# A change to a kernel

A Trainium2 kernel in Tile for eight cores. Each change is traced through the code before it is run; then its result is given, and at the end why.

## The inputs

From the reference program:

~~~python
kernel_name = 'mk_prb_d1_jaxref_r4_a8c214'
_drawn_inputs = setup_float32
def setup_float32(seed: int=0):
    np.random.seed(seed)
    _w = jnp.asarray
    def _L0_attn_setup():
        import jax, jax.numpy as jnp
        import numpy as np
        LAMBDA_0 = 1.0
        EPS = 1e-06
        key = jax.random.key(0)
        ks = jax.random.split(key, 5)
        B, T, D, H = (4, 512, 256, 128)
        x = jax.random.normal(ks[0], (B, T, D), dtype=jnp.float32)
        Wq = jax.random.normal(ks[1], (H, D), dtype=jnp.float32) * D ** (-0.5)
        Wk = jax.random.normal(ks[2], (H, D), dtype=jnp.float32) * D ** (-0.5)
        Wv = jax.random.normal(ks[3], (H, D), dtype=jnp.float32) * D ** (-0.5)
        Wo = jax.random.normal(ks[4], (D, H), dtype=jnp.float32) * H ** (-0.5)
        bq = jnp.zeros((H,), jnp.float32)
        bk = jnp.zeros((H,), jnp.float32)
        bv = jnp.zeros((H,), jnp.float32)
        bo = jnp.zeros((D,), jnp.float32)
        return {'x': x, 'Wq': Wq, 'bq': bq, 'Wk': Wk, 'bk': bk, 'Wv': Wv, 'bv': bv, 'Wo': Wo, 'bo': bo}
    _L0_attn_in = _L0_attn_setup()
    def _L0_ffn_setup():
        import jax, jax.numpy as jnp
        import numpy as np
        IN_DIM = 256
        OUT_DIM = 256
        NUM_EXPERTS = 8
        TOP_K = 2
        key = jax.random.key(0)
        ks = jax.random.split(key, 5)
        s = 1.0 / np.sqrt(IN_DIM)
        x = jax.random.normal(ks[0], (4, 512, IN_DIM), dtype=jnp.float32)
        Wg = jax.random.uniform(ks[1], (IN_DIM, NUM_EXPERTS), jnp.float32, -s, s)
        bg = jnp.zeros((NUM_EXPERTS,), jnp.float32)
        We = jax.random.uniform(ks[2], (NUM_EXPERTS, OUT_DIM, IN_DIM), jnp.float32, -s, s)
        be = jax.random.uniform(ks[3], (NUM_EXPERTS, OUT_DIM), jnp.float32, -s, s)
        return {'x': x, 'Wg': Wg, 'bg': bg, 'We': We, 'be': be}
    _L0_ffn_in = _L0_ffn_setup()
    _d = {'L0_attn_x': _L0_attn_in['x'], 'L0_attn_Wq': _L0_attn_in['Wq'], 'L0_attn_bq': _L0_attn_in['bq'], 'L0_attn_Wk': _L0_attn_in['Wk'], 'L0_attn_bk': _L0_attn_in['bk'], 'L0_attn_Wv': _L0_attn_in['Wv'], 'L0_attn_bv': _L0_attn_in['bv'], 'L0_attn_Wo': _L0_attn_in['Wo'], 'L0_attn_bo': _L0_attn_in['bo'], 'L0_ffn_Wg': _L0_ffn_in['Wg'], 'L0_ffn_bg': _L0_ffn_in['bg'], 'L0_ffn_We': _L0_ffn_in['We'], 'L0_ffn_be': _L0_ffn_in['be']}
    _x0 = _d['L0_attn_x']
    _d['L0_attn_x'] = jax.random.normal(jax.random.fold_in(jax.random.key(0), 1), (4, 2048, 256), dtype=_x0.dtype)
    del _x0
    return _d
def setup_float32(seed=0):
    import zlib
    import numpy as np
    out = dict(_drawn_inputs(seed))
    spreads = {'L0_attn_bq': (0.0, 0.1),
     'L0_attn_bk': (0.0, 0.1),
     'L0_attn_bv': (0.0, 0.1),
     'L0_attn_bo': (0.0, 2.0),
     'L0_ffn_bg': (0.0, 2.0)}
    factors = {'L0_ffn_Wg': 8.0, 'L0_ffn_We': 8.0, 'L0_ffn_be': 191.986}
    for name, (base, spread) in spreads.items():
        noise = np.random.default_rng([zlib.crc32(name.encode()), seed]).standard_normal(out[name].shape)
        drawn = base * np.exp(spread * noise) if base else spread * noise
        out[name] = jnp.asarray(drawn.astype(out[name].dtype))
    for name, factor in factors.items():
        out[name] = (out[name] * factor).astype(out[name].dtype)
    return out
def setup_inputs():
    return {k: jnp.asarray(v).astype(jnp.bfloat16) for k, v in setup_float32(0).items()}
~~~

## The kernel

This version passes the check below. Lines that stand in the diff are not repeated here, as marked.

~~~python
from concourse import mybir, bass
from concourse.libnrt import PhysicalAddress
from concourse.masks import make_identity, make_upper_triangular
from concourse.replica_groups import logical_to_physical_core_id, get_dma_mask_from_physical
import numpy as np
BF = mybir.dt.bfloat16
FH = mybir.dt.float16
F32 = mybir.dt.float32
U32 = mybir.dt.uint32
AL = mybir.AluOpType
AF = mybir.ActivationFunctionType
AX = mybir.AxisListType
E = mybir.EngineType
NT = 8
NPIECE = 4
NS_STEPS = 7
# ... lines 17 to 22 stand in the diff
    k = np.arange(K)
    lam = (a + b) / 2 + (b - a) / 2 * np.cos(np.pi * (2 * k + 1) / (2 * K))
    order, rem = [], list(lam)
    gx = np.linspace(a, b, 400)
    cur = np.ones(400)
    while rem:
        best = min(rem, key=lambda l: np.max(np.abs(cur * (1 - gx / l))))
        rem.remove(best)
        order.append(best)
        cur = cur * (1 - gx / best)
    return [float(np.float16(v)) for v in order]
def ns_schedule(b):
    c = 2.0 / (1.0 + b)
    lo = c
    scs = []
    for _ in range(NS_STEPS):
        lo2 = 1 - (1 - lo) ** 2
        sc = 2.0 / (lo2 + 1.0)
        scs.append(sc)
        lo = lo2 * sc
    return c, scs
def kernel(tc, ins, outs):
    nc = tc.nc
    V, A, G, T = nc.vector, nc.scalar, nc.gpsimd, nc.tensor
    out = outs[0]
# ... lines 48 to 54 stand in the diff
        coef.append(w / g_)
        w *= -1.0 / g_
    c_ns, scs = ns_schedule(S_MAX)
    X0 = 512.0
    from contextlib import ExitStack
    with ExitStack() as es:
        P = es.enter_context(tc.sbuf_pool(name="sb", bufs=1))
        PN = es.enter_context(tc.psum_pool(name="pn", bufs=4))
        PW = es.enter_context(tc.psum_pool(name="pw", bufs=4))
        def sb(shape, dt, name):
            return P.tile(shape, dt, name=name)
        def pn(name, dt=F32, n=512):
            return PN.tile([128, n], dt, name=name, tag="n")
        def pw(name, dt=F32, n=512):
            return PW.tile([128, n], dt, name=name, tag="w")
        recv = sb([128, 8, NT, 256], BF, "recv")
        srecv = sb([128, 128], FH, "srecv")
        mrecv = sb([128, 256], BF, "mrecv")
        osb = sb([128, NT, 256], BF, "osb")
# ... lines 74 to 198 stand in the diff
                rank = arm.logical % 8
                pr = arm.logical ^ 1
                d = PhysicalAddress.from_phys(logical_to_physical_core_id(pr, arm.node_id_4), node_id=arm.node_id_4)
                mask = get_dma_mask_from_physical(arm.pa.phys, d.phys)
# ... lines 203 to 340 stand in the diff
            V.max(mx[:, n, :], lg[:, n, :])
            V.max_index(mi[:, n, :], mx[:, n, :], lg[:, n, :])
        mif = sb([128, NT, 2], F32, "mif")
        V.tensor_copy(mif[:], mi[:, :, 0:2])
        sel = sb([128, NT, 8], F32, "sel")
        sel2 = sb([128, NT, 8], F32, "sel2")
        i8 = iota8[:].unsqueeze(1).to_broadcast([128, NT, 8])
        V.tensor_tensor(sel[:], i8, mif[:, :, 0:1].to_broadcast([128, NT, 8]), AL.is_equal)
        V.tensor_tensor(sel2[:], i8, mif[:, :, 1:2].to_broadcast([128, NT, 8]), AL.is_equal)
        V.tensor_tensor(sel[:], sel[:], sel2[:], AL.add)
        V.tensor_tensor(lg[:], lg[:], mx[:, :, 0:1].to_broadcast([128, NT, 8]), AL.subtract)
        ex = sb([128, NT, 8], F32, "ex")
        A.activation(ex[:], lg[:], AF.Exp)
        V.tensor_tensor(ex[:], ex[:], sel[:], AL.mult)
        gs = sb([128, NT], F32, "gs")
        V.tensor_reduce(gs[:], ex[:], AX.X, AL.add)
        V.reciprocal(gs[:], gs[:])
# ... lines 358 to 374 stand in the diff
            for e2 in range(2):
                for c in range(2):
                    for a in range(2):
# ... lines 378 to 394 stand in the diff
            s0 = logical_to_physical_core_id(r, 0)
# ... lines 396 to 410 stand in the diff
                rank = arm.logical % 8
                if rank:
                    d = PhysicalAddress.from_phys(logical_to_physical_core_id(arm.logical - rank, arm.node_id_4), node_id=arm.node_id_4)
                    mask = get_dma_mask_from_physical(arm.pa.phys, d.phys)
                    cc.remote_dma(recv[:, rank, sl], osb[:, sl], remote_sem=cc.sems[2 + p], pid=d.pnc, routing_id=d.rid, dma_engine_mask=mask)
                else:
                    cc.wait_inc(cc.sems[2 + p], tot, acquire=[recv[:, r, sl] for r in range(1, 8)])
                    for r in range(1, 8):
                        (nc.sync if r % 2 else nc.scalar).dma_start(out=outv[r][:, sl], in_=recv[:, r, sl])
~~~

## The check

Each version is built for the chip and then run in the instruction-level simulator with its race detector on. The run must end, and the outputs must be finite and agree with the reference within bounds. A version can fail by a data race, a semaphore race, a deadlock, NaN or inf, wrong values, a read of memory that it has not written, or a refusal by the build. The simulator fills memory that was never written with NaN and refuses most reads of bytes that still belong to an earlier tile. Tile gives a tile its slot at its first write; tiles of one tag take their slots in the order in which the code first writes them, while other ready work may be reordered; a deadlock over slots is found when the kernel is built.

## Change 1, to the kernel above

~~~diff
--- before.py
+++ after.py
@@ -17,6 +17,7 @@
 S_MAX = 1921.0
 CHEB_K = 8
 CHEB_HI = 6.8
+WARM = 20
 def input_shard_spec():
     return {"L0_attn_x": (("core_a", "core_b"), "hbm", None)}
 def cheb_roots(K, a, b):
@@ -48,7 +49,7 @@
     x = ins["L0_attn_x"]
     xv = x[:, :, :].rearrange("b (n p) d -> p (b n) d", p=128)
     outv = out[:, :, :].rearrange("b (h n p) d -> (b h) p n d", h=2, p=128)
-    gT_dram = nc.dram_tensor("gT_scratch", [64, 128], FH)
+    gT_dram = nc.dram_tensor("gT_scratch", [8, NT * 128], FH)
     gam = cheb_roots(CHEB_K, 1.0, CHEB_HI)
     coef, w = [], 1.0
     for g_ in gam:
@@ -74,125 +75,153 @@
         cc = es.enter_context(tc.collective(
             replica_groups=[list(range(8))], shared_outs=[recv[:], srecv[:], mrecv[:]], sems=2 + NPIECE))
         x_sb = sb([128, NT, 256], BF, "x_sb")
+        wnat = sb([128, 3, 256], BF, "wnat")
+        wo = sb([128, 2, 128], BF, "wo")
         for i in range(4):
             (nc.sync if i % 2 == 0 else nc.scalar).dma_start(out=x_sb[:, 2 * i:2 * i + 2, :], in_=xv[:, 2 * i:2 * i + 2, :])
-        wnat = sb([128, 3, 256], BF, "wnat")
         for i, n in enumerate(("k", "q", "v")):
-            nc.sync.dma_start(out=wnat[:, i, :], in_=ins["L0_attn_W" + n][:, :])
-        wo = sb([128, 2, 128], BF, "wo")
-        nc.scalar.dma_start(out=wo[:], in_=ins["L0_attn_Wo"][:, :].rearrange("(a p) h -> p a h", p=128))
-        brow = sb([1, 256], BF, "brow")
-        nc.scalar.dma_start(out=brow[:, 0:128], in_=ins["L0_attn_bk"][:].unsqueeze(0))
-        nc.scalar.dma_start(out=brow[:, 128:256], in_=ins["L0_attn_bq"][:].unsqueeze(0))
+            (nc.scalar if i == 0 else nc.sync).dma_start(out=wnat[:, i, :], in_=ins["L0_attn_W" + n][:, :])
+        brow = sb([1, 2, 128], BF, "brow")
+        nc.scalar.dma_start(out=brow[:, 0, :], in_=ins["L0_attn_bk"][:].unsqueeze(0))
+        nc.sync.dma_start(out=wo[:], in_=ins["L0_attn_Wo"][:, :].rearrange("(a p) h -> p a h", p=128))
+        nc.sync.dma_start(out=brow[:, 1, :], in_=ins["L0_attn_bq"][:].unsqueeze(0))
         bv = sb([128, 1], BF, "bv")
-        nc.scalar.dma_start(out=bv[:], in_=ins["L0_attn_bv"][:].unsqueeze(1))
+        nc.sync.dma_start(out=bv[:], in_=ins["L0_attn_bv"][:].unsqueeze(1))
         wg = sb([128, 2, 8], BF, "wg")
         nc.sync.dma_start(out=wg[:], in_=ins["L0_ffn_Wg"][:, :].rearrange("(a p) e -> p a e", p=128))
         bg = sb([1, 8], BF, "bg")
         nc.sync.dma_start(out=bg[:], in_=ins["L0_ffn_bg"][:].unsqueeze(0))
+        be = sb([8, 256], BF, "be")
+        nc.sync.dma_start(out=be[:], in_=ins["L0_ffn_be"][:, :])
+        bo8 = sb([8, 256], BF, "bo8")
+        nc.sync.dma_start(out=bo8[:], in_=ins["L0_attn_bo"][:].unsqueeze(0).to_broadcast([8, 256]))
         we = sb([128, 8, 2, 256], BF, "we")
         for i in range(2):
             nc.sync.dma_start(out=we[:, 4 * i:4 * i + 4], in_=ins["L0_ffn_We"][4 * i:4 * i + 4, :, :].rearrange("e (a p) i -> p e a i", p=128))
+        warm = sb([128, 512], FH, "warm")
+        V.memset(warm[:], 0.0)
         ident = sb([128, 128], FH, "ident")
         make_identity(nc, ident[:])
+        ones = sb([1, 128], FH, "ones")
+        V.memset(ones[:], 1.0)
         identb = sb([128, 128], BF, "identb")
-        make_identity(nc, identb[:])
+        V.tensor_copy(identb[:], ident[:])
         triu = sb([128, 128], FH, "triu")
         make_upper_triangular(nc, triu[:], val=1.0, diag=True)
-        ones = sb([1, 128], FH, "ones")
-        G.memset(ones[:], 1.0)
-        im2 = sb([128, 128], FH, "im2")
-        G.tensor_scalar(im2[:], ident[:], -2.0, None, AL.mult)
-        ix0 = sb([128, 128], FH, "ix0")
-        G.tensor_scalar(ix0[:], ident[:], X0, None, AL.mult)
-        i1g = sb([128, 128], FH, "i1g")
-        G.tensor_scalar(i1g[:], ident[:], 1.0 - gam[0], None, AL.mult)
-        ig = sb([128, CHEB_K, 128], FH, "ig")
-        iw = sb([128, CHEB_K, 128], FH, "iw")
-        for k in range(CHEB_K):
-            if k:
-                G.tensor_scalar(ig[:, k, :], ident[:], -gam[k], None, AL.mult)
-            G.tensor_scalar(iw[:, k, :], ident[:], coef[k], None, AL.mult)
-        epst = sb([128, 1], F32, "epst")
-        G.memset(epst[:], 1e-5)
-        besel = sb([64, 8, 256], BF, "besel")
-        G.memset(besel[:], 0.0)
-        for n in range(NT):
-            G.dma_start(out=besel[8 * n:8 * n + 8, n, :], in_=ins["L0_ffn_be"][:, :])
-        bo8 = sb([64, 256], BF, "bo8")
-        nc.scalar.dma_start(out=bo8[:], in_=ins["L0_attn_bo"][:].unsqueeze(0).to_broadcast([64, 256]))
-        zero = sb([128, 256], FH, "zero")
-        G.memset(zero[:], 0.0)
         iota8 = sb([128, 8], F32, "iota8")
         G.iota(iota8[:], pattern=[[1, 8]], base=0, channel_multiplier=0, allow_small_or_imprecise_dtypes=True)
+        zero = sb([128, 128], FH, "zero")
+        G.memset(zero[:], 0.0)
+        zb = sb([128, 256], BF, "zb")
+        G.memset(zb[:], 0.0)
+        im2 = sb([128, 128], FH, "im2")
+        ix0 = sb([128, 128], FH, "ix0")
+        i1g = sb([128, 128], FH, "i1g")
+        ig0 = sb([128, 128], FH, "ig0")
+        ig = sb([128, CHEB_K, 128], FH, "ig")
+        for t, f in [(im2[:], -2.0), (ix0[:], X0), (i1g[:], 1.0 - gam[0]), (ig0[:], 1.0 / gam[0])] + [(ig[:, k, :], gam[0] - gam[k]) for k in range(1, CHEB_K - 1)]:
+            A.mul(t, ident[:], f)
         def bc(t, n, m=128):
             return t.unsqueeze(1).to_broadcast([128, n, m])
+        def fl(t):
+            return t.rearrange("p n t -> p (n t)")
+        pwm = pn("pwm")
+        for i in range(WARM):
+            T.matmul(pwm[:], lhsT=warm[:, 0:128], rhs=warm[:], start=True, stop=True)
         st = sb([128, NT, 6], F32, "st")
         mv = sb([128, NT, 2], F32, "mv")
+        rstd = sb([128, NT], F32, "rstd")
+        nmr = sb([128, NT], F32, "nmr")
+        xn = sb([128, NT, 256], FH, "xn")
+        xnT = sb([128, 2, NT, 128], FH, "xnT")
+        wkT = sb([128, 2, 128], FH, "wkT")
+        wqT = sb([128, 2, 128], FH, "wqT")
+        wvoT = sb([128, 2, 256], FH, "wvoT")
+        k_ = sb([128, NT, 128], FH, "k_")
+        q_ = sb([128, NT, 128], FH, "q_")
+        u = sb([128, NT, 128], FH, "u")
+        scr = sb([128, NT, 128], BF, "scr")
+        ss = sb([128, NT], F32, "ss")
+        rn = sb([128, NT], F32, "rn")
+        vws = sb([128, NT, 256], BF, "vws")
+        s_ = sb([128, NT], F32, "s_")
+        psum_s = pn("ps_s")
+        ptk = pw("ptk", BF, 1024)
+        for c in range(2):
+            T.transpose(ptk[:, c * 128:(c + 1) * 128], wnat[:, 0, c * 128:(c + 1) * 128], identb[:])
+        A.copy(fl(wkT[:]), ptk[:, 0:256])
+        for g in range(2):
+            pk = pn("pk")
+            T.matmul(pk[:], lhsT=ones[:], rhs=brow[:, 0:1, :].to_broadcast([1, 4, 128]), start=True, stop=False)
+            for h in range(2):
+                n0 = 4 * g + 2 * h
+                for n in (n0, n0 + 1):
+                    V.bn_stats(st[:, n, :], x_sb[:, n, :])
+                    V.bn_aggr(mv[:, n, :], st[:, n, :])
+                G.tensor_scalar(rstd[:, n0:n0 + 2], mv[:, n0:n0 + 2, 1], 1e-5, -0.5, AL.add, AL.pow)
+                V.scalar_tensor_tensor(nmr[:, n0:n0 + 2], mv[:, n0:n0 + 2, 0], -1.0, rstd[:, n0:n0 + 2], AL.mult, AL.mult)
+                A.activation(xn[:, n0, :], x_sb[:, n0, :], AF.Identity, bias=nmr[:, n0:n0 + 1], scale=rstd[:, n0:n0 + 1])
+                V.tensor_scalar(xn[:, n0 + 1, :], x_sb[:, n0 + 1, :], mv[:, n0 + 1, 0:1], rstd[:, n0 + 1:n0 + 2], AL.subtract, AL.mult)
+                pt = pw("pt", FH, 1024)
+                for i in range(2):
+                    for c in range(2):
+                        T.transpose(pt[:, (c * 2 + i) * 128:(c * 2 + i + 1) * 128], xn[:, n0 + i, c * 128:(c + 1) * 128], ident[:])
+                A.copy(xnT[:, :, n0:n0 + 2, :], pt[:, 0:512].rearrange("p (c n t) -> p c n t", c=2, n=2))
+                for n in (n0, n0 + 1):
+                    for c in range(2):
+                        T.matmul(pk[:, (n % 4) * 128:(n % 4 + 1) * 128], lhsT=xnT[:, c, n, :], rhs=wkT[:, c, :], start=False, stop=(c == 1 and n == 4 * g + 3))
+            sl = slice(4 * g, 4 * g + 4)
+            A.copy(fl(k_[:, sl]), pk[:])
+            V.tensor_tensor(scr[:, sl], k_[:, sl], k_[:, sl], AL.mult)
+            V.tensor_reduce(ss[:, sl], scr[:, sl], AX.X, AL.add)
+            G.tensor_scalar(ss[:, sl], ss[:, sl], 0.5, 1e-6, AL.pow, AL.add)
+            V.reciprocal(rn[:, sl], ss[:, sl])
+            for n in range(4 * g, 4 * g + 4):
+                if n % 2:
+                    A.mul(u[:, n, :], k_[:, n, :], rn[:, n:n + 1])
+                else:
+                    V.tensor_scalar(u[:, n, :], k_[:, n, :], rn[:, n:n + 1], None, AL.mult)
+            for n in range(4 * g, 4 * g + 4):
+                T.matmul(psum_s[:, 0:128], lhsT=u[:, n, :], rhs=u[:, n, :], start=(n == 0), stop=(n == NT - 1))
+        ssum = sb([128, 128], FH, "ssum")
+        V.tensor_copy(ssum[:], psum_s[:, 0:128])
+        for c in range(2):
+            T.transpose(ptk[:, (2 + c) * 128:(3 + c) * 128], wnat[:, 1, c * 128:(c + 1) * 128], identb[:])
+            T.transpose(ptk[:, (4 + c) * 128:(5 + c) * 128], wo[:, c, :], identb[:])
+        A.copy(fl(wqT[:]), ptk[:, 256:512])
+        woT = sb([128, 256], BF, "woT")
+        A.copy(woT[:], ptk[:, 512:768])
+        pl = pw("pl")
         for n in range(NT):
-            V.bn_stats(st[:, n, :], x_sb[:, n, :])
-            V.bn_aggr(mv[:, n, :], st[:, n, :])
-        lnv = sb([128, NT], F32, "lnv")
-        rstd = sb([128, NT], F32, "rstd")
-        A.activation(lnv[:], mv[:, :, 1], AF.Ln, bias=epst[:], scale=1.0)
-        A.activation(rstd[:], lnv[:], AF.Exp, scale=-0.5)
-        xn = sb([128, NT, 256], FH, "xn")
-        for n in range(NT):
-            V.tensor_scalar(xn[:, n, :], x_sb[:, n, :], mv[:, n, 0:1], rstd[:, n:n + 1], AL.subtract, AL.mult)
-        xnT = sb([128, 2, NT, 128], FH, "xnT")
-        for n2 in range(NT // 4):
-            pt = pw("pt", FH, 1024)
-            for i in range(4):
-                for c in range(2):
-                    T.transpose(pt[:, (c * 4 + i) * 128:(c * 4 + i + 1) * 128], xn[:, n2 * 4 + i, c * 128:(c + 1) * 128], ident[:])
-            V.tensor_copy(xnT[:, :, n2 * 4:n2 * 4 + 4, :], pt[:].rearrange("p (c n t) -> p c n t", c=2, n=4))
-        wall = sb([128, 2, 512], FH, "wall")
-        pt = pw("ptw", BF, 1024)
-        for i in range(2):
             for c in range(2):
-                T.transpose(pt[:, (c * 2 + i) * 128:(c * 2 + i + 1) * 128], wnat[:, i, c * 128:(c + 1) * 128], identb[:])
-        A.copy(wall[:, :, 0:256], pt[:, 0:512].rearrange("p (c f) -> p c f", c=2))
-        for a in range(2):
-            T.transpose(pt[:, 512 + a * 128:512 + (a + 1) * 128], wo[:, a, :], identb[:])
-        woT = sb([128, 256], BF, "woT")
-        A.copy(woT[:], pt[:, 512:768])
+                T.matmul(pl[:, n * 8:(n + 1) * 8], lhsT=xnT[:, c, n, :], rhs=wg[:, c, :], start=(n == 0 and c == 0), stop=False)
+            T.matmul(pl[:, n * 8:(n + 1) * 8], lhsT=ones[:], rhs=bg[:], start=False, stop=(n == NT - 1))
+        lg = sb([128, NT, 8], F32, "lg")
+        V.tensor_copy(fl(lg[:]), pl[:, 0:64])
         pvo = pw("pvo")
         for c in range(2):
             T.matmul(pvo[:, c * 256:(c + 1) * 256], lhsT=wnat[:, 2, c * 128:(c + 1) * 128], rhs=woT[:], start=True, stop=True)
-        A.copy(wall[:, :, 256:512], pvo[:].rearrange("p (c f) -> p c f", c=2))
+        A.copy(fl(wvoT[:]), pvo[:])
         pb = pw("pb")
         T.matmul(pb[0:1, 0:256], lhsT=bv[:], rhs=woT[:], start=True, stop=True)
-        ball = sb([1, 512], FH, "ball")
-        A.copy(ball[:, 0:256], brow[:])
-        A.copy(ball[:, 256:512], pb[0:1, 0:256])
-        kq = sb([128, NT, 256], FH, "kq")
-        s_ = sb([128, NT], F32, "s_")
-        ss = sb([128, NT], F32, "ss")
-        scr = sb([128, 2, 128], FH, "scr")
-        vws = sb([128, NT, 256], BF, "vws")
-        for n in range(NT):
-            pp = pw("pp")
-            for c in range(2):
-                T.matmul(pp[:], lhsT=xnT[:, c, n, :], rhs=wall[:, c, :], start=(c == 0), stop=False)
-            T.matmul(pp[:], lhsT=ones[:], rhs=ball[:], start=False, stop=True)
-            A.copy(kq[:, n, :], pp[:, 0:256])
-            A.activation(scr[:, 0, :], kq[:, n, 0:128], AF.Square, accum_out=ss[:, n:n + 1])
-            V.scalar_tensor_tensor(scr[:, 1, :], kq[:, n, 0:128], 1.0, kq[:, n, 128:256], AL.mult, AL.mult, accum_out=s_[:, n:n + 1])
-            V.tensor_scalar(vws[:, n, :], pp[:, 256:512], s_[:, n:n + 1], None, AL.mult)
-        rn = sb([128, NT], F32, "rn")
-        V.tensor_scalar(ss[:], ss[:], 1e-19, None, AL.max)
-        A.activation(ss[:], ss[:], AF.Ln)
-        A.activation(ss[:], ss[:], AF.Exp, scale=0.5)
-        V.tensor_scalar(ss[:], ss[:], 1e-6, None, AL.add)
-        V.reciprocal(rn[:], ss[:])
-        u = sb([128, NT, 128], FH, "u")
-        for n in range(NT):
-            V.tensor_scalar(u[:, n, :], kq[:, n, 0:128], rn[:, n:n + 1], None, AL.mult)
-        psum_s = pn("ps_s")
-        for n in range(NT):
-            T.matmul(psum_s[:, 0:128], lhsT=u[:, n, :], rhs=u[:, n, :], start=(n == 0), stop=(n == NT - 1))
-        ssum = sb([128, 128], FH, "ssum")
-        V.tensor_copy(ssum[:], psum_s[:, 0:128])
+        bvo = sb([1, 256], FH, "bvo")
+        A.copy(bvo[:], pb[0:1, 0:256])
+        for g in range(2):
+            pq = pw("pq")
+            T.matmul(pq[:], lhsT=ones[:], rhs=brow[:, 1:2, :].to_broadcast([1, 4, 128]), start=True, stop=False)
+            for n in range(4 * g, 4 * g + 4):
+                for c in range(2):
+                    T.matmul(pq[:, (n % 4) * 128:(n % 4 + 1) * 128], lhsT=xnT[:, c, n, :], rhs=wqT[:, c, :], start=False, stop=(c == 1 and n == 4 * g + 3))
+            A.copy(fl(q_[:, 4 * g:4 * g + 4]), pq[:])
+        for i in range(4):
+            pv = pw("pv")
+            T.matmul(pv[:], lhsT=ones[:], rhs=bvo[:].unsqueeze(1).to_broadcast([1, 2, 256]), start=True, stop=False)
+            for n in (2 * i, 2 * i + 1):
+                for c in range(2):
+                    T.matmul(pv[:, (n % 2) * 256:(n % 2 + 1) * 256], lhsT=xnT[:, c, n, :], rhs=wvoT[:, c, :], start=False, stop=(c == 1 and n % 2 == 1))
+            for n in (2 * i, 2 * i + 1):
+                V.scalar_tensor_tensor(scr[:, n, :], k_[:, n, :], 1.0, q_[:, n, :], AL.mult, AL.mult, accum_out=s_[:, n:n + 1])
+                A.mul(vws[:, n, :], pv[:, (n % 2) * 256:(n % 2 + 1) * 256], s_[:, n:n + 1])
         def partner_send(dst, src, zsrc, sem):
             n_inc = 0
             for arm in tc.SwitchCoreId([E.Pool], n=128):
@@ -203,138 +232,7 @@
                 cc.remote_dma(dst, src if rank % 2 == 0 else zsrc, remote_sem=sem, pid=d.pnc, routing_id=d.rid, dma_engine_mask=mask)
                 n_inc = bin(mask).count("1")
             cc.wait_inc(sem, n_inc, acquire=[dst])
-        partner_send(srecv[:], ssum[:], zero[:, 0:128], cc.sems[0])
-        uT = sb([128, NT, 128], FH, "uT")
-        qT = sb([128, NT, 128], FH, "qT")
-        for src, dst in ((u[:], uT), (kq[:, :, 128:256], qT)):
-            pt = pw("ptu", FH, 1024)
-            for n in range(NT):
-                T.transpose(pt[:, n * 128:(n + 1) * 128], src[:, n, :], ident[:])
-            V.tensor_copy(dst[:].rearrange("p n t -> p (n t)"), pt[:])
-        Xs, Ys = [], []
-        for g in range(2):
-            ps = pn("psS")
-            T.matmul(ps[:], lhsT=ident[:], rhs=bc(ident[:], 4), start=True, stop=False)
-            for c in range(4 * g + 3):
-                lo = max(c + 1 - 4 * g, 0)
-                T.matmul(ps[:, lo * 128:512], lhsT=u[:, c, :], rhs=bc(u[:, c, :], 4 - lo), start=False, stop=False)
-            T.matmul(ps[:], lhsT=ident[:], rhs=bc(srecv[:], 4), start=False, stop=True)
-            Y = P.tile([128, 4, 128], FH, name="Y%d" % g, tag="Y%d" % g, bufs=2)
-            A.activation(Y[:].rearrange("p n t -> p (n t)"), ps[:], AF.Copy, scale=c_ns)
-            X = P.tile([128, 4, 128], FH, name="X%d" % g, tag="X%d" % g, bufs=2)
-            V.scalar_tensor_tensor(X[:], Y[:], -0.5 * X0, bc(ix0[:], 4), AL.mult, AL.add)
-            Xs.append(X)
-            Ys.append(Y)
-        pscale = c_ns / X0
-        for k in range(NS_STEPS):
-            for g in range(2):
-                X, Y = Xs[g], Ys[g]
-                if k > 0:
-                    px = pn("px")
-                    for j in range(4):
-                        T.matmul(px[:, j * 128:(j + 1) * 128], lhsT=Y[:, j, :], rhs=X[:, j, :], start=(j == 0), stop=(j == 3))
-                if k < NS_STEPS - 1:
-                    py = pn("py")
-                    T.matmul(py[:], lhsT=im2[:], rhs=Y[:].rearrange("p n t -> p (n t)"), start=True, stop=False)
-                    for j in range(4):
-                        T.matmul(py[:, j * 128:(j + 1) * 128], lhsT=Y[:, j, :], rhs=Y[:, j, :], start=False, stop=(j == 3))
-                    Y2 = P.tile([128, 4, 128], FH, name="Y%d" % g, tag="Y%d" % g, bufs=2)
-                    A.activation(Y2[:].rearrange("p n t -> p (n t)"), py[:], AF.Copy, scale=-scs[k])
-                    Ys[g] = Y2
-                if k > 0:
-                    X2 = P.tile([128, 4, 128], FH, name="X%d" % g, tag="X%d" % g, bufs=2)
-                    V.scalar_tensor_tensor(X2[:].rearrange("p n t -> p (n t)"), px[:], -0.5, X[:].rearrange("p n t -> p (n t)"), AL.mult, AL.add)
-                    Xs[g] = X2
-            pscale *= 2.0 * scs[k]
-        YT = sb([128, NT, 128], FH, "YT")
-        YQY = sb([128, NT, 2, 128], FH, "YQY")
-        Am = sb([128, NT, 128], FH, "Am")
-        Rs, pX = [None, None], [None, None]
-        for g in range(2):
-            X = Xs[g]
-            py = pn("pyt")
-            for j in range(4):
-                T.matmul(py[:, j * 128:(j + 1) * 128], lhsT=X[:, j, :], rhs=uT[:, 4 * g + j, :], start=(j == 0), stop=(j == 3))
-            A.activation(YT[:, 4 * g:4 * g + 4, :].rearrange("p n t -> p (n t)"), py[:], AF.Copy, scale=pscale)
-        for g in range(2):
-            pg = pn("pg")
-            T.matmul(pg[:], lhsT=ident[:], rhs=bc(i1g[:], 4), start=True, stop=False)
-            for j in range(4):
-                T.matmul(pg[:, j * 128:(j + 1) * 128], lhsT=uT[:, 4 * g + j, :], rhs=YT[:, 4 * g + j, :], start=False, stop=(j == 3))
-            R = P.tile([128, 4, 128], FH, name="R%d" % g, tag="R%d" % g, bufs=2)
-            V.tensor_tensor(R[:], pg[:].rearrange("p (n t) -> p n t", n=4), bc(triu[:], 4), AL.mult)
-            Rs[g] = R
-            pa = pn("pa")
-            T.matmul(pa[:], lhsT=ident[:], rhs=bc(ident[:], 4), start=True, stop=False)
-            for j in range(4):
-                T.matmul(pa[:, j * 128:(j + 1) * 128], lhsT=uT[:, 4 * g + j, :], rhs=YT[:, 4 * g + j, :], start=False, stop=(j == 3))
-            A.copy(Am[:, 4 * g:4 * g + 4, :].rearrange("p n t -> p (n t)"), pa[:])
-        for g in range(2):
-            pX[g] = pn("pX")
-            T.matmul(pX[g][:], lhsT=ident[:], rhs=bc(iw[:, 0, :], 4), start=True, stop=False)
-        for k in range(1, CHEB_K):
-            for g in range(2):
-                R = Rs[g]
-                T.matmul(pX[g][:], lhsT=iw[:, k, :], rhs=R[:].rearrange("p n t -> p (n t)"), start=False, stop=(k == CHEB_K - 1))
-                if k < CHEB_K - 1:
-                    pr = pn("pr")
-                    T.matmul(pr[:], lhsT=ig[:, k, :], rhs=R[:].rearrange("p n t -> p (n t)"), start=True, stop=False)
-                    for j in range(4):
-                        T.matmul(pr[:, j * 128:(j + 1) * 128], lhsT=Am[:, 4 * g + j, :], rhs=R[:, j, :], start=False, stop=(j == 3))
-                    R2 = P.tile([128, 4, 128], FH, name="R%d" % g, tag="R%d" % g, bufs=2)
-                    V.tensor_tensor(R2[:], pr[:].rearrange("p (n t) -> p n t", n=4), bc(triu[:], 4), AL.mult)
-                    Rs[g] = R2
-            if k == 1:
-                for g in range(2):
-                    X = Xs[g]
-                    p1 = pw("p1")
-                    p2 = pw("p2")
-                    for j in range(4):
-                        n = 4 * g + j
-                        T.matmul(p1[:, j * 128:(j + 1) * 128], lhsT=uT[:, n, :], rhs=X[:, j, :], start=(j == 0), stop=(j == 3))
-                        T.matmul(p2[:, j * 128:(j + 1) * 128], lhsT=YT[:, n, :], rhs=qT[:, n, :], start=(j == 0), stop=(j == 3))
-                    A.activation(YQY[:, 4 * g:4 * g + 4, 1, :], p1[:].rearrange("p (n t) -> p n t", n=4), AF.Copy, scale=pscale)
-                    A.copy(YQY[:, 4 * g:4 * g + 4, 0, :], p2[:].rearrange("p (n t) -> p n t", n=4))
-        XT = sb([128, NT, 128], FH, "XT")
-        A.copy(XT[:, 0:4, :].rearrange("p n t -> p (n t)"), pX[0][:])
-        V.tensor_copy(XT[:, 4:8, :].rearrange("p n t -> p (n t)"), pX[1][:])
-        scT = sb([128, NT, 128], FH, "scT")
-        Z = sb([128, NT, 128], FH, "Z")
-        for i in range(4):
-            pz = pn("pz")
-            for j in range(2):
-                n = 2 * i + j
-                T.matmul(pz[:, j * 256:(j + 1) * 256], lhsT=XT[:, n, :], rhs=YQY[:, n, :, :].rearrange("p a t -> p (a t)"), start=(j == 0), stop=(j == 1))
-            pzv = pz[:].rearrange("p (n a t) -> p n a t", n=2, a=2)
-            A.copy(Z[:, 2 * i:2 * i + 2, :], pzv[:, :, 1, :])
-            V.tensor_tensor(scT[:, 2 * i:2 * i + 2, :], pzv[:, :, 0, :], bc(triu[:], 2), AL.mult)
-        pm = pn("pm")
-        for n in range(NT):
-            T.matmul(pm[:, 0:256], lhsT=Z[:, n, :], rhs=vws[:, n, :], start=(n == 0), stop=(n == NT - 1))
-        msum = sb([128, 256], BF, "msum")
-        A.copy(msum[:], pm[:, 0:256])
-        zb = sb([128, 256], BF, "zb")
-        G.memset(zb[:], 0.0)
-        mpre = sb([128, NT, 256], BF, "mpre")
-        for i in range(4):
-            pmm = pn("pmm")
-            first = True
-            for j in range(2):
-                c = 2 * i + j
-                for n in range(c):
-                    T.matmul(pmm[:, j * 256:(j + 1) * 256], lhsT=Z[:, n, :], rhs=vws[:, n, :], start=first, stop=(n == c - 1 and j == 1))
-                    first = False
-            if i == 0:
-                A.copy(mpre[:, 1, :], pmm[:, 256:512])
-            else:
-                A.copy(mpre[:, 2 * i:2 * i + 2, :].rearrange("p n t -> p (n t)"), pmm[:])
-        pl = pw("pl")
-        for n in range(NT):
-            for c in range(2):
-                T.matmul(pl[:, n * 8:(n + 1) * 8], lhsT=xnT[:, c, n, :], rhs=wg[:, c, :], start=(n == 0 and c == 0), stop=False)
-            T.matmul(pl[:, n * 8:(n + 1) * 8], lhsT=ones[:], rhs=bg[:], start=False, stop=(n == NT - 1))
-        lg = sb([128, NT, 8], F32, "lg")
-        V.tensor_copy(lg[:].rearrange("p n e -> p (n e)"), pl[:, 0:64])
+        partner_send(srecv[:], ssum[:], zero[:], cc.sems[0])
         mx = sb([128, NT, 8], F32, "mx")
         mi = sb([128, NT, 8], U32, "mi")
         for n in range(NT):
@@ -358,17 +256,121 @@
         gate = sb([128, NT, 8], FH, "gate")
         V.tensor_tensor(gate[:], ex[:], gs[:].unsqueeze(2).to_broadcast([128, NT, 8]), AL.mult)
         pgt = pw("pgt", FH, 1024)
-        T.transpose(pgt[0:64, 0:128], gate[:].rearrange("p n e -> p (n e)"), ident[:])
-        gT = sb([64, 128], FH, "gT")
-        V.tensor_copy(gT[:], pgt[0:64, 0:128])
-        nc.sync.dma_start(out=gT_dram[:, :], in_=gT[:])
-        gB = sb([128, NT, 8, 128], FH, "gB")
+        for n in range(NT):
+            T.transpose(pgt[0:8, n * 128:(n + 1) * 128], gate[:, n, :], ident[:])
+        gT = sb([8, NT, 128], FH, "gT")
+        A.copy(fl(gT[:]), pgt[0:8, :])
+        nc.sync.dma_start(out=gT_dram[:, :], in_=fl(gT[:]))
+        gB = sb([128, 8, NT * 128], FH, "gB")
         for i in range(2):
-            nc.sync.dma_start(out=gB[:, 4 * i:4 * i + 4].rearrange("p n e t -> p (n e t)"),
-                              in_=gT_dram[32 * i:32 * i + 32, :].flatten().unsqueeze(0).to_broadcast([128, 4096]))
-        G.tensor_tensor(besel[:], besel[:], bo8[:].unsqueeze(1).to_broadcast([64, 8, 256]), AL.add)
-        G.affine_select(out=besel[:], in_=besel[:], pattern=[[-8, 8], [0, 256]], compare_op=AL.is_ge, fill=0.0, base=0, channel_multiplier=1)
-        G.affine_select(out=besel[:], in_=besel[:], pattern=[[8, 8], [0, 256]], compare_op=AL.is_ge, fill=0.0, base=7, channel_multiplier=-1)
+            nc.sync.dma_start(out=gB[:, :, i * 512:(i + 1) * 512],
+                              in_=gT_dram[:, i * 512:(i + 1) * 512].unsqueeze(0).to_broadcast([128, 8, 512]))
+        beb = sb([8, 256], FH, "beb")
+        V.tensor_tensor(beb[:], be[:], bo8[:], AL.add)
+        uT = sb([128, NT, 128], FH, "uT")
+        qT = sb([128, NT, 128], FH, "qT")
+        for src, dst in ((u, uT), (q_, qT)):
+            pt = pw("ptu", FH, 1024)
+            for n in range(NT):
+                T.transpose(pt[:, n * 128:(n + 1) * 128], src[:, n, :], ident[:])
+            A.copy(fl(dst[:]), pt[:])
+        Xs, Ys = [], []
+        for g in range(2):
+            ps = pn("psS")
+            T.matmul(ps[:], lhsT=ident[:], rhs=bc(ident[:], 4), start=True, stop=False)
+            for c in range(4 * g + 3):
+                lo = max(c + 1 - 4 * g, 0)
+                T.matmul(ps[:, lo * 128:512], lhsT=u[:, c, :], rhs=bc(u[:, c, :], 4 - lo), start=False, stop=False)
+            T.matmul(ps[:], lhsT=ident[:], rhs=bc(srecv[:], 4), start=False, stop=True)
+            Y = P.tile([128, 4, 128], FH, name="Y%d" % g, tag="Y%d" % g, bufs=2)
+            A.activation(fl(Y[:]), ps[:], AF.Copy, scale=c_ns)
+            X = P.tile([128, 4, 128], FH, name="X%d" % g, tag="X%d" % g, bufs=2)
+            V.scalar_tensor_tensor(X[:], Y[:], -0.5 * X0, bc(ix0[:], 4), AL.mult, AL.add)
+            Xs.append(X)
+            Ys.append(Y)
+        pscale = c_ns / X0
+        for k in range(NS_STEPS):
+            for g in range(2):
+                X, Y = Xs[g], Ys[g]
+                if k < NS_STEPS - 1:
+                    py = pn("py")
+                    T.matmul(py[:], lhsT=im2[:], rhs=fl(Y[:]), start=True, stop=False)
+                    for j in range(4):
+                        T.matmul(py[:, j * 128:(j + 1) * 128], lhsT=Y[:, j, :], rhs=Y[:, j, :], start=False, stop=(j == 3))
+                    Y2 = P.tile([128, 4, 128], FH, name="Y%d" % g, tag="Y%d" % g, bufs=2)
+                    A.activation(fl(Y2[:]), py[:], AF.Copy, scale=-scs[k])
+                    Ys[g] = Y2
+                if k > 0:
+                    px = pn("px")
+                    for j in range(4):
+                        T.matmul(px[:, j * 128:(j + 1) * 128], lhsT=Y[:, j, :], rhs=X[:, j, :], start=(j == 0), stop=(j == 3))
+                    X2 = P.tile([128, 4, 128], FH, name="X%d" % g, tag="X%d" % g, bufs=2)
+                    V.scalar_tensor_tensor(fl(X2[:]), px[:], -0.5, fl(X[:]), AL.mult, AL.add)
+                    Xs[g] = X2
+            pscale *= 2.0 * scs[k]
+        YT = sb([128, NT, 128], FH, "YT")
+        YQY = sb([128, NT, 2, 128], FH, "YQY")
+        Am = sb([128, NT, 128], FH, "Am")
+        Rs, pX = [None, None], [None, None]
+        for g in range(2):
+            X = Xs[g]
+            py = pn("pyt")
+            for j in range(4):
+                T.matmul(py[:, j * 128:(j + 1) * 128], lhsT=X[:, j, :], rhs=uT[:, 4 * g + j, :], start=(j == 0), stop=(j == 3))
+            A.activation(fl(YT[:, 4 * g:4 * g + 4, :]), py[:], AF.Copy, scale=pscale)
+        for g in range(2):
+            pa = pn("pa")
+            T.matmul(pa[:], lhsT=ident[:], rhs=bc(i1g[:], 4), start=True, stop=False)
+            for j in range(4):
+                T.matmul(pa[:, j * 128:(j + 1) * 128], lhsT=uT[:, 4 * g + j, :], rhs=YT[:, 4 * g + j, :], start=False, stop=(j == 3))
+            R = P.tile([128, 4, 128], FH, name="R%d" % g, tag="R%d" % g, bufs=2)
+            V.scalar_tensor_tensor(R[:], pa[:].rearrange("p (n t) -> p n t", n=4), -1.0 / (gam[0] * gam[1]), bc(triu[:], 4), AL.mult, AL.mult)
+            Rs[g] = R
+            A.copy(fl(Am[:, 4 * g:4 * g + 4, :]), pa[:])
+        for g in range(2):
+            pX[g] = pn("pX")
+            T.matmul(pX[g][:], lhsT=ident[:], rhs=bc(ig0[:], 4), start=True, stop=False)
+        for k in range(1, CHEB_K):
+            for g in range(2):
+                R = Rs[g]
+                if k < CHEB_K - 1:
+                    pr = pn("pr")
+                    T.matmul(pr[:], lhsT=ig[:, k, :], rhs=fl(R[:]), start=True, stop=False)
+                    for j in range(4):
+                        T.matmul(pr[:, j * 128:(j + 1) * 128], lhsT=Am[:, 4 * g + j, :], rhs=R[:, j, :], start=False, stop=(j == 3))
+                    R2 = P.tile([128, 4, 128], FH, name="R%d" % g, tag="R%d" % g, bufs=2)
+                    V.scalar_tensor_tensor(R2[:], pr[:].rearrange("p (n t) -> p n t", n=4), -1.0 / gam[k + 1], bc(triu[:], 4), AL.mult, AL.mult)
+                    Rs[g] = R2
+                T.matmul(pX[g][:], lhsT=ident[:], rhs=fl(R[:]), start=False, stop=(k == CHEB_K - 1))
+            if k == 1:
+                for g in range(2):
+                    X = Xs[g]
+                    p1 = pw("p1")
+                    p2 = pw("p2")
+                    for j in range(4):
+                        n = 4 * g + j
+                        T.matmul(p1[:, j * 128:(j + 1) * 128], lhsT=uT[:, n, :], rhs=X[:, j, :], start=(j == 0), stop=(j == 3))
+                        T.matmul(p2[:, j * 128:(j + 1) * 128], lhsT=YT[:, n, :], rhs=qT[:, n, :], start=(j == 0), stop=(j == 3))
+                    A.activation(YQY[:, 4 * g:4 * g + 4, 1, :], p1[:].rearrange("p (n t) -> p n t", n=4), AF.Copy, scale=pscale)
+                    A.copy(YQY[:, 4 * g:4 * g + 4, 0, :], p2[:].rearrange("p (n t) -> p n t", n=4))
+        XT = sb([128, NT, 128], FH, "XT")
+        A.copy(fl(XT[:, 0:4, :]), pX[0][:])
+        V.tensor_copy(fl(XT[:, 4:8, :]), pX[1][:])
+        scT = sb([128, NT, 128], FH, "scT")
+        Z = sb([128, NT, 128], FH, "Z")
+        for i in range(4):
+            pz = pn("pz")
+            for j in range(2):
+                n = 2 * i + j
+                T.matmul(pz[:, j * 256:(j + 1) * 256], lhsT=XT[:, n, :], rhs=YQY[:, n, :, :].rearrange("p a t -> p (a t)"), start=(j == 0), stop=(j == 1))
+            pzv = pz[:].rearrange("p (n a t) -> p n a t", n=2, a=2)
+            A.copy(Z[:, 2 * i:2 * i + 2, :], pzv[:, :, 1, :])
+            V.tensor_tensor(scT[:, 2 * i:2 * i + 2, :], pzv[:, :, 0, :], bc(triu[:], 2), AL.mult)
+        pm = pn("pm")
+        for n in range(NT):
+            T.matmul(pm[:, 0:256], lhsT=Z[:, n, :], rhs=vws[:, n, :], start=(n == 0), stop=(n == NT - 1))
+        msum = sb([128, 256], BF, "msum")
+        A.copy(msum[:], pm[:, 0:256])
         weT = sb([128, 2, 8, 256], BF, "weT")
         for i in range(4):
             pt = pw("pte", BF, 1024)
@@ -378,17 +380,24 @@
                         o = ((c * 2 + e2) * 2 + a) * 128
                         T.transpose(pt[:, o:o + 128], we[:, 2 * i + e2, a, c * 128:(c + 1) * 128], identb[:])
             A.copy(weT[:, :, 2 * i:2 * i + 2, :].rearrange("p c e o -> p c (e o)"), pt[:].rearrange("p (c f) -> p c f", c=2))
-        base = sb([128, NT, 256], F32, "base")
-        for n in range(NT):
-            xg = P.tile([128, 2, 8, 128], FH, name="xg", tag="xg", bufs=2)
+        xgs, pfs = {}, {}
+        def gating(n, eng):
+            xgs[n] = P.tile([128, 2, 8, 128], FH, name="xg", tag="xg", bufs=5)
             for c in range(2):
-                V.tensor_tensor(xg[:, c], xnT[:, c, n, :].unsqueeze(1).to_broadcast([128, 8, 128]), gB[:, n], AL.mult)
-            pf = pw("pf")
-            T.matmul(pf[:, 0:256], lhsT=gT[:], rhs=besel[:, n, :], start=True, stop=False)
+                eng.tensor_tensor(xgs[n][:, c], xnT[:, c, n, :].unsqueeze(1).to_broadcast([128, 8, 128]), gB[:, :, n * 128:(n + 1) * 128], AL.mult)
+        def ffn(n):
+            if n % 2 == 0:
+                pfs[n // 2] = pw("pf")
+            pf = pfs[n // 2][:, (n % 2) * 256:(n % 2 + 1) * 256]
+            T.matmul(pf, lhsT=gT[:, n, :], rhs=beb[:], start=(n % 2 == 0), stop=False)
             for c in range(2):
                 for e in range(8):
-                    T.matmul(pf[:, 0:256], lhsT=xg[:, c, e, :], rhs=weT[:, c, e, :], start=False, stop=(c == 1 and e == 7))
-            V.tensor_tensor(base[:, n, :], pf[:, 0:256], x_sb[:, n, :], AL.add)
+                    T.matmul(pf, lhsT=xgs[n][:, c, e, :], rhs=weT[:, c, e, :], start=False, stop=False)
+        NB = 4
+        gating(NB, G)
+        for n in range(NB):
+            gating(n, V)
+            ffn(n)
         partner_send(mrecv[:], msum[:], zb[:], cc.sems[1])
         tot = 0
         for r in range(1, 8):
@@ -396,15 +405,27 @@
             d0 = logical_to_physical_core_id(0, 0)
             tot += bin(get_dma_mask_from_physical(s0, d0)).count("1")
         per = NT // NPIECE
+        mpre = sb([128, NT, 256], BF, "mpre")
+        pmc = pn("pmc")
+        T.matmul(pmc[:, 0:256], lhsT=identb[:], rhs=mrecv[:], start=True, stop=False)
         for p in range(NPIECE):
             for j in range(per):
                 n = p * per + j
-                po = pn("po")
-                T.matmul(po[:, 0:256], lhsT=scT[:, n, :], rhs=vws[:, n, :], start=True, stop=False)
+                if n > NB:
+                    gating(n, V)
+                if n >= NB:
+                    ffn(n)
                 if n:
-                    T.matmul(po[:, 0:256], lhsT=qT[:, n, :], rhs=mpre[:, n, :], start=False, stop=False)
-                T.matmul(po[:, 0:256], lhsT=qT[:, n, :], rhs=mrecv[:], start=False, stop=True)
-                V.tensor_tensor(osb[:, n, :], po[:, 0:256], base[:, n, :], AL.add)
+                    A.copy(mpre[:, n, :], pmc[:, 0:256])
+                    m_n = mpre[:, n, :]
+                else:
+                    m_n = mrecv[:]
+                if n < NT - 1:
+                    T.matmul(pmc[:, 0:256], lhsT=Z[:, n, :], rhs=vws[:, n, :], start=False, stop=(n == NT - 2))
+                pf = pfs[n // 2][:, (n % 2) * 256:(n % 2 + 1) * 256]
+                T.matmul(pf, lhsT=scT[:, n, :], rhs=vws[:, n, :], start=False, stop=False)
+                T.matmul(pf, lhsT=qT[:, n, :], rhs=m_n, start=False, stop=True)
+                V.tensor_tensor(osb[:, n, :], pf, x_sb[:, n, :], AL.add)
             sl = slice(p * per, (p + 1) * per)
             nc.sync.dma_start(out=outv[0][:, sl], in_=osb[:, sl])
             for arm in tc.SwitchCoreId([E.Pool, E.SP, E.Activation], n=128):
~~~

### Trace

1. Diff inventory, in order.
 - `WARM = 20` is new, and `gT_dram` becomes [8, 1024] FH.
 - Loads: `wnat` and `wo` are declared earlier, `brow` becomes [1,2,128], `be` and `bo8` become [8,256], and `besel` goes.
 - Constants: `warm`, `zb`, `ig0` are added, `ig` now holds differences, and `iw` and `epst` go.
 - Front end: `pwm` in tag "n"; k, q, v in separate PSUM tiles; `pow` on `G`; `scr` becomes BF.
 - `pl`/`lg`, the gate, `gT` and `gB` move after the first send.
 - Newton loop: `py` now precedes `px`.
 - Chebyshev: scaled `R`, shifted `Am`.
 - Tail: `xg` with 5 slots, `pf` tiles shared by two n, and `pmc` as a running prefix. `base`, `po` and `pmm` go.

2. Tag "n", four banks. First writes run `pwm`, `pk` (g=0), `ps_s`, `pk` (g=1). `psum_s = pn("ps_s")` stands earlier, but its slot comes at the first `T.matmul(psum_s...)`, after `pk` g=0 has been copied out. `ps_s` is held until `ssum`. Nobody reads `pwm`, so its writers alone release it. Later `pX[0]` and `pX[1]` hold two banks and `pr` alternates over the other two. `pz` and `pm` run after `XT` releases `pX`, then `pmc` holds one. No slot cycle appears.

3. Tag "w", four banks. `ptk` is held from the first transposes until `A.copy(woT[:], ptk[:, 512:768])`. Four `pt` tiles share the other three, each freed by its copy to `xnT`. Could `ptk` wait on something that needs its own slot? Its last transposes need only `wnat`, `wo` and `identb`, so it cannot. Then come `pl`, `pvo`, `pb`, `pq`, `pv`, `pgt`, `ptu`, `p1`/`p2` and `pte`, each evacuated locally. `pfs[0]`..`pfs[3]` fill four slots at the end.

4. Layer norm. `rstd = (var + 1e-5) ** -0.5` on `G`, from SBUF `mv` to SBUF F32, so PSUM is not involved. `nmr = -mean * rstd` feeds Identity with scale `rstd`, giving (x - mean)·rstd; the odd n use the subtract/mult form. For g=1, h=1, n0 is 6 and columns 6:8 of both scalars are written first. The Trainium skill does not say whether the Pool engine takes `pow`; a residual risk of refusal stays.

5. Projections. `pk` opens with a 512-column bias matmul, `start=True`, setting every column's bit. The later matmuls use `start=False` and add. `pq` does the same with `brow[:, 1:2, :]`, and `pv` with `bvo` repeated twice. Shapes: `ones` [1,128] against [1,4,128] gives 512 columns, one bank. `wvoT` c-half is [128,256], and n=7 lands at 256:512.

6. `scr` is BF: does the norm lose too much? Each square carries about 2^-9 relative rounding, and 128 of them average out in an F32 reduce into `ss`. `s_` is F32 through `accum_out`. The later overwrite of `scr[:, n, :]` follows the reduce, a hazard on one tile that Tile tracks. The clamp at 1e-19 is gone, but ss is a sum of squares of 128 biased projections, positive, and 1e-6 is added before the reciprocal.

7. First send: `zero[:]` is now [128,128] and `ssum` is [128,128], matching `srecv`. The semaphore is still `cc.sems[0]` and the count is unchanged.

8. Gate path. Eight transposes give `pgt[0:8, n*128:...]`, FH out of FH, 1024 columns in one bank. `gT` goes to `gT_dram` as [8,1024]. Each read takes eight rows and 512 columns into `gB[:, :, i*512:...]`. Rows are experts, so `gB[:, e, n*128+t]` is gate e of token t, as `gating` uses it. The DRAM read after write lies on one named tensor that Tile tracks; reads overlap the whole-tensor write. `beb` adds `bo8` to every expert row; gates sum to one, so bo enters once.

9. Newton loop. `X, Y = Xs[g], Ys[g]` is captured before `Ys[g] = Y2`, so `px` still uses the old `Y`. With two slots per tag, at k=1 `Y2` takes the slot whose last reader was k=0's `py`. At k=6 only `px` runs. No tile is needed after release.

10. Chebyshev algebra. Old: X = Σ coef_k R_k, R_{k+1} = (M - g_k) R_k. New `pa` = M - g_0, from `i1g` = (1 - g_0)I. First `R` = -(M - g_0)/(g_0 g_1), which is coef_1 R_1. `pr` = (g_0 - g_k)R + Am·R = (M - g_k)R, scaled by -1/g_{k+1}, which is the ratio coef_{k+1}/coef_k. At k=6 the scale uses `gam[7]`, in range. `ig` is written for k=1..6 and read for k=1..6. `pX` starts with `ig0` = I/g_0 and adds k=1..7, stopping at k=7. Rounding g_0 - g_k to FH costs about 2^-11, small. `R` slots: `pX` reads the old `R` after `pr`, with two slots enough.

11. `xg` slots. Order of first writes is 4 (on `G`), 0, 1, 2, 3: five slots. n=5 is written after `ffn(4)`, and slot 0's reader `ffn(0)` has long been issued. n=6 and 7 reuse those of `ffn(1)`, `ffn(2)`. Neither a free pool nor strict rotation blocks: strict rotation would give n=5 the slot of n=4, whose reader precedes it.

12. `pf` flags. `ffn(0)` clears the bank with `start=True` on columns 0:256. `ffn(1)` writes 256:512 with `start=False`; the PSUM page of the Trainium skill says bits set only on addressed columns, so its first matmul overwrites and the rest add. For n=4 the half is finished and read by `V` before `ffn(5)` writes the other half of that bank. Is this a bank collision? They are one tile, and same-bank pairs of different engines are serialized within a tensor. No second `start=True` hits the bank, so half 0 survives.

13. `pmc`. `identb`·`mrecv` starts it; at n=1 the copy holds mrecv + Z_0ᵀv_0. At n=7 it holds the terms 0..6, the last added at n=6 with `stop=True`. n=0 uses `mrecv` directly. This equals the old mpre plus mrecv. The same PSUM page allows a synchronised read of a partial sum, and `A.copy` against the next matmul is an ordered pair on the same bytes.

14. Second send: `msum` is written before it, and `zb` is set early. Could `T` stall on `pmc` before some core's `msum` is made? `msum` depends on `pm`, ahead in the code, and in `partner_send` the send stands before `cc.wait_inc`. `G`'s gating of tile 4 depends only on `gB` and `xnT`. No cycle between partners.

15. Output. `pf` then holds bias, experts and attention; `x_sb` is added once. `osb` pieces and counts of `cc.sems[2 + p]` stay. Removed names (`kq`, `wall`, `iw`, `besel`, `base`) have no printed reader. SBUF totals roughly 165 KiB against 208, not close.

16. Weighing. No certain fault appears. The riskiest new access is the second half of each `pf` bank, closed by `start=(n % 2 == 0)` with column-wise bits. What remains is the legality of `pow` on `G` and small rounding shifts. The forecast is a pass.

Verdict before the run: it passes the check (chance of passing: 83 in 100).

### Result

The version was refused by the build.

~~~text
AssertionError: tensor_scalar on nc.gpsimd: op0=add and op1=pow must each be one of bypass, add, subtract, mult, max, min, is_equal, is_gt, is_ge, is_le, is_lt, the Pool engine's TENSOR_SCALAR op set (neuron-cc: NCC_IXCG966 "Instruction engine check failed (Pool)"; a bit-vector op pair is a Vector-engine-only form there, NCC_IBIR766). not_equal and the bit-vector ops run on nc.vector.tensor_scalar; divide, pow, mod and abs_max on neither engine's tensor_scalar
~~~

## Trying a fix

Step 4 named this risk: the message's `op0=add and op1=pow` is the `rstd` line on `G`. The `ss` line has the same slip as `op0=pow`, which step 4 missed. The message bars `pow` on Vector too, so the `Ln`/`Exp` pair on `A` supplies both powers.

~~~diff
--- before.py
+++ after.py
@@ -159,5 +159,7 @@
                     V.bn_stats(st[:, n, :], x_sb[:, n, :])
                     V.bn_aggr(mv[:, n, :], st[:, n, :])
-                G.tensor_scalar(rstd[:, n0:n0 + 2], mv[:, n0:n0 + 2, 1], 1e-5, -0.5, AL.add, AL.pow)
+                V.tensor_scalar(rstd[:, n0:n0 + 2], mv[:, n0:n0 + 2, 1], 1e-5, None, AL.add)
+                A.activation(rstd[:, n0:n0 + 2], rstd[:, n0:n0 + 2], AF.Ln)
+                A.activation(rstd[:, n0:n0 + 2], rstd[:, n0:n0 + 2], AF.Exp, scale=-0.5)
                 V.scalar_tensor_tensor(nmr[:, n0:n0 + 2], mv[:, n0:n0 + 2, 0], -1.0, rstd[:, n0:n0 + 2], AL.mult, AL.mult)
                 A.activation(xn[:, n0, :], x_sb[:, n0, :], AF.Identity, bias=nmr[:, n0:n0 + 1], scale=rstd[:, n0:n0 + 1])
@@ -175,5 +177,8 @@
             V.tensor_tensor(scr[:, sl], k_[:, sl], k_[:, sl], AL.mult)
             V.tensor_reduce(ss[:, sl], scr[:, sl], AX.X, AL.add)
-            G.tensor_scalar(ss[:, sl], ss[:, sl], 0.5, 1e-6, AL.pow, AL.add)
+            V.tensor_scalar(ss[:, sl], ss[:, sl], 1e-19, None, AL.max)
+            A.activation(ss[:, sl], ss[:, sl], AF.Ln)
+            A.activation(ss[:, sl], ss[:, sl], AF.Exp, scale=0.5)
+            V.tensor_scalar(ss[:, sl], ss[:, sl], 1e-6, None, AL.add)
             V.reciprocal(rn[:, sl], ss[:, sl])
             for n in range(4 * g, 4 * g + 4):
~~~

No printed `pow` remains, and every new operation has the form that the passing kernel used for `rstd` and `ss`. No tile is added, so the slot and space counts stay. The in-place steps on `rstd` and `ss` are ordered on their bytes. The remaining risk is a second fault that the refusal hid: another build check, the shared `pf` banks, or values shifted by the BF `scr`. A pass is likely. Chance of passing: 80 in 100.

The patched version stopped with an error in the simulator.

~~~text
concourse.bass_interp.WorkerFailure: Worker process crashed during simulation: 1 (exit code 1), 2 (exit code 1), 6 (exit code 1)
Worker 1 raised RuntimeError: Attempt to read from psum tensor pmc_1310 but that data is in the middle of an accumulation group.
(The other workers' errors are in this exception's `raised`, and on stderr.)
~~~

### A second try, on top of the first

The build refusal is gone, so the first cause held; a second fault now shows. The message says that `pmc` is read in the middle of an accumulation group. The change opens it with `start=True, stop=False` on `mrecv` and adds `Z` products, closing only at n=6. But `A.copy(mpre[:, n, :], pmc[:, 0:256])` reads it from n=1. A repair can keep the same running sum with every group closed before its read. An F32 sum `mrun` in SBUF keeps it, with one closed matmul per step. The `pf` tiles may have a similar slip: `ffn(1)` opens the second half before `V` reads the first at n=0. One bank per n cures it: n=0 to 3 take four slots, and `ffn(4)` follows the read for n=0.

~~~diff
--- before.py
+++ after.py
@@ -392,8 +392,7 @@
                 eng.tensor_tensor(xgs[n][:, c], xnT[:, c, n, :].unsqueeze(1).to_broadcast([128, 8, 128]), gB[:, :, n * 128:(n + 1) * 128], AL.mult)
         def ffn(n):
-            if n % 2 == 0:
-                pfs[n // 2] = pw("pf")
-            pf = pfs[n // 2][:, (n % 2) * 256:(n % 2 + 1) * 256]
-            T.matmul(pf, lhsT=gT[:, n, :], rhs=beb[:], start=(n % 2 == 0), stop=False)
+            pfs[n] = pw("pf")
+            pf = pfs[n][:, 0:256]
+            T.matmul(pf, lhsT=gT[:, n, :], rhs=beb[:], start=True, stop=False)
             for c in range(2):
                 for e in range(8):
@@ -412,6 +411,6 @@
         per = NT // NPIECE
         mpre = sb([128, NT, 256], BF, "mpre")
-        pmc = pn("pmc")
-        T.matmul(pmc[:, 0:256], lhsT=identb[:], rhs=mrecv[:], start=True, stop=False)
+        mrun = sb([128, 256], F32, "mrun")
+        V.tensor_copy(mrun[:], mrecv[:])
         for p in range(NPIECE):
             for j in range(per):
@@ -422,11 +421,13 @@
                     ffn(n)
                 if n:
-                    A.copy(mpre[:, n, :], pmc[:, 0:256])
+                    A.copy(mpre[:, n, :], mrun[:])
                     m_n = mpre[:, n, :]
                 else:
                     m_n = mrecv[:]
                 if n < NT - 1:
-                    T.matmul(pmc[:, 0:256], lhsT=Z[:, n, :], rhs=vws[:, n, :], start=False, stop=(n == NT - 2))
-                pf = pfs[n // 2][:, (n % 2) * 256:(n % 2 + 1) * 256]
+                    pmc = pn("pmc")
+                    T.matmul(pmc[:, 0:256], lhsT=Z[:, n, :], rhs=vws[:, n, :], start=True, stop=True)
+                    V.tensor_tensor(mrun[:], pmc[:, 0:256], mrun[:], AL.add)
+                pf = pfs[n][:, 0:256]
                 T.matmul(pf, lhsT=scT[:, n, :], rhs=vws[:, n, :], start=False, stop=False)
                 T.matmul(pf, lhsT=qT[:, n, :], rhs=m_n, start=False, stop=True)
~~~

Every `pmc` and `pf` read now follows a `stop=True`, and no bank holds a second open group. The sum stays F32 and is rounded once into `mpre`, as before. `mrun` adds 1 KiB per partition. `ffn(4)` to `ffn(7)` wait for slots whose last readers stand earlier, so no slot cycle appears. What remains is a value error or a race that the stop hid. Chance of passing: 85 in 100.

The patched version passed the check.

The last run confirms that both refusals are gone; the patched version was not run on a chip. The patch cures the `pow` fault. `mrun` meets the simulator's rule on `pmc`; it gives up the PSUM prefix for an add on `V` per step. The split of `pf`, which gives up the shared banks, was not tested alone: the "similar slip" is unproven, since `stop=True` at n=0 precedes that read.

## Why change 1 failed

The deciding rule is the Pool engine's op set for `tensor_scalar`, which comes from the build's message. Before the change the two powers ran as `Ln` and `Exp` on ScalarE, and the printed `G.tensor_scalar` calls used only `AL.mult`.

The second fault falls under a rule of the simulator: with matmuls written as `pmc`'s are, it refuses a read of PSUM data that is in the middle of an accumulation group. Before the change each `pmm` tile held one group, for one or two prefixes, and the group was closed before the copy to `mpre`. The Trainium skill's page "PSUM — Partial Sum Buffer" says that the hardware allows a synchronised read of a partial sum, so this second refusal is the check's own and shows no wrong value on a chip.

On a chip. The build refuses this version, so no program exists and nothing reaches a chip.

The trace in hindsight. Step 4 met the right line. It left "a residual risk of refusal" and went on: the operand memory was checked, but the op was not tested, and step 16 kept the open question beside a forecast of a pass.

Step 6 passed over the second `pow`. It discussed the BF rounding and the lost 1e-19 clamp without quoting the line that takes the square root on `G`.

The printed code offered a warning. The removed lines `A.activation(lnv[:], mv[:, :, 1], AF.Ln, bias=epst[:], scale=1.0)` and `A.activation(rstd[:], lnv[:], AF.Exp, scale=-0.5)` used two ScalarE instructions for what one new line does, and no printed line of the passing kernel uses `AL.pow`.

Step 13 met the second fault and cleared it by what the hardware allows. It did not ask whether the simulator accepts the read, and step 16 named the `pf` banks, not `pmc`, as the riskiest new access.

Step 1 is wrong in some details. `pl` and `lg` now stand before `partner_send(srecv[:], ssum[:], zero[:], cc.sems[0])`, where the old code had them after it. The gate, `gT` and `gB` stood after that send already. `zb` is moved earlier, not added, and `be` is a new tile. None of this bears on the refusals.

To carry over. When a change gives a `tensor_scalar` a new op, as here in place of ScalarE `Ln`/`Exp` pairs, check each of its ops against that engine's own op set. If no printed call or skill page supports the op, weigh refusal by the build as a leading outcome. Where a PSUM tile is read before its group's `stop=True`, weigh refusal by the simulator too, even if the hardware allows the read.
